# First round of the x-ring pipeline unrolled ahead of the loops on the load queue and the Vector engine

A Trainium2 kernel in raw Bass, reviewed for correctness before it was run.

## The reference

~~~python
import numpy as np
import jax
import jax.numpy as jnp
def _softmax(x, axis=-1):
    return jax.nn.softmax(x, axis=axis)
def _gelu(x):
    return jax.nn.gelu(x, approximate=True)
def _silu(x):
    return jax.nn.silu(x)
def _sigmoid(x):
    return jax.nn.sigmoid(x)
def _layernorm(x, axis=-1, eps=1e-05):
    m = jnp.mean(x, axis=axis, keepdims=True)
    v = jnp.var(x, axis=axis, keepdims=True)
    return (x - m) / jnp.sqrt(v + eps)
def _scatter_add(tgt, idx, src, axis=0):
    return tgt.at[idx].add(src)
def _segment_sum(src, seg, n):
    return jax.ops.segment_sum(src, seg, n)
kernel_name = 'mk_rec_standalone_d1_rec_r8_c2b940'
def setup_inputs(seed: int=0):
    np.random.seed(seed)
    _w = jnp.asarray
    def _rec_inputs():
        import jax
        import jax.numpy as jnp
        _rk = jax.random.key(seed)
        r_x = jax.random.randint(jax.random.fold_in(_rk, 1), (1024, 20000), 0, 2, jnp.int32)
        return r_x
    r_x = _rec_inputs()
    def _L0_rec_setup():
        import jax, jax.numpy as jnp
        import numpy as np
        B, F, D = (1024, 20000, 16)
        key = jax.random.key(seed)
        k1, k2, k3 = jax.random.split(key, 3)
        x = jax.random.randint(k1, (B, F), 0, 2, dtype=jnp.int32)
        emb_w = jax.random.normal(k2, (F, D), dtype=jnp.float32) * 0.05
        bias_w = jax.random.normal(k3, (F, 1), dtype=jnp.float32) * 0.05
        g_bias = jnp.zeros((), dtype=jnp.float32)
        return {'x': x, 'emb_w': emb_w, 'bias_w': bias_w, 'g_bias': g_bias}
    _L0_rec_all = _L0_rec_setup()
    _L0_rec_in = {k: v for k, v in _L0_rec_all.items() if k in ('emb_w', 'bias_w', 'g_bias')}
    del _L0_rec_all
    return {'r_x': r_x, 'L0_rec_emb_w': _L0_rec_in['emb_w'], 'L0_rec_bias_w': _L0_rec_in['bias_w'], 'L0_rec_g_bias': _L0_rec_in['g_bias']}
def reference(r_x, L0_rec_emb_w, L0_rec_bias_w, L0_rec_g_bias):
    import jax
    import jax.numpy as jnp
    def _L0_rec_ref(x, emb_w, bias_w, g_bias):
        import jax, jax.numpy as jnp
        import numpy as np
        B, F, D = (1024, 20000, 16)
        mask = (x > 0).astype(emb_w.dtype)
        ev = mask @ emb_w
        rowsq = jnp.sum(emb_w * emb_w, axis=1)
        sum_sq = mask @ rowsq
        second = 0.5 * (jnp.sum(ev * ev, axis=-1) - sum_sq)
        linear = g_bias + mask @ bias_w
        return linear + second[:, None]
    y = _L0_rec_ref(r_x, L0_rec_emb_w, L0_rec_bias_w, L0_rec_g_bias)
    return y
_drawn_inputs = setup_inputs
def setup_inputs(seed=0):
    import zlib
    import numpy as np
    out = dict(_drawn_inputs(seed))
    spreads = {}
    factors = {}
    for name, (base, spread) in spreads.items():
        noise = np.random.default_rng([zlib.crc32(name.encode()), seed]).standard_normal(out[name].shape)
        drawn = base * np.exp(spread * noise) if base else spread * noise
        out[name] = jnp.asarray(drawn.astype(out[name].dtype))
    for name, factor in factors.items():
        out[name] = (out[name] * factor).astype(out[name].dtype)
    return out
~~~

## The kernel before

This version passed the check below.

~~~python
from contextlib import ExitStack
import concourse.bass as bass
from concourse import mybir
BATCH, FEATURES, DIM = 1024, 20000, 16
P = 128
TILES = FEATURES // P
REST = FEATURES - TILES * P
GROUPS = BATCH // P
COLS = DIM + 1
PARTS = 3
X_SLOTS = 6
MASK_SLOTS = 3
PIECE = 4
ROUNDS = 6
TAIL = [4, 4, 2, 1, 1]
def fm_kernel(nc, x_t, emb, bias, g, out):
    fp32, bf16, i32 = mybir.dt.float32, mybir.dt.bfloat16, mybir.dt.int32
    ALU = mybir.AluOpType
    AX_X = mybir.AxisListType.X
    assert ROUNDS * X_SLOTS * PIECE + sum(TAIL) == TILES and len(TAIL) <= X_SLOTS
    assert X_SLOTS % MASK_SLOTS == 0
    USES = X_SLOTS // MASK_SLOTS
    x_main = x_t[0:TILES * P, :].rearrange("(p t) b -> p t b", t=TILES)
    x_rest = x_t[TILES * P:FEATURES, :]
    emb_main = emb[0:TILES * P, :].rearrange("(p t) d -> p t d", t=TILES)
    emb_rest = emb[TILES * P:FEATURES, :]
    bias_main = bias[0:TILES * P, :].rearrange("(p t) o -> p (t o)", t=TILES)
    bias_rest = bias[TILES * P:FEATURES, :]
    ctx = ExitStack()
    with ctx:
        def sb(name, shape, dt):
            return ctx.enter_context(nc.sbuf_tensor(name, shape, dt))
        def sem(name):
            return ctx.enter_context(nc.semaphore(name))
        x_ring = [sb(f"x_ring{s}", [P, PIECE, BATCH], i32) for s in range(X_SLOTS)]
        masks = [sb(f"masks{m}", [P, PIECE, BATCH], bf16) for m in range(MASK_SLOTS)]
        x_rem = sb("x_rem", [REST, BATCH], i32)
        mask_rem = sb("mask_rem", [REST + 1, BATCH], bf16)
        emb_raw = sb("emb_raw", [P, TILES + 1, DIM], fp32)
        emb_left = sb("emb_left", [P, TILES + 1, DIM], fp32)
        lin_raw = sb("lin_raw", [P, TILES + 1], fp32)
        half_sq = sb("half_sq", [P, TILES + 1], fp32)
        lin = sb("lin", [P, TILES + 1], fp32)
        lin_left = sb("lin_left", [P, TILES + 1], fp32)
        weights = sb("weights", [P, TILES + 1, PARTS, COLS], bf16)
        sums = sb("sums", [P, GROUPS, COLS], fp32)
        y = sb("y", [P, GROUPS], fp32)
        acc = ctx.enter_context(nc.psum_tensor("acc", [P, GROUPS, 512], fp32))
        s_blank = sem("s_blank")
        s_ones = sem("s_ones")
        s_w = sem("s_w")
        s_xrem = sem("s_xrem")
        s_prep = sem("s_prep")
        s_maskrem = sem("s_maskrem")
        s_x = [sem(f"s_x{s}") for s in range(X_SLOTS)]
        s_mask = [sem(f"s_mask{s}") for s in range(X_SLOTS)]
        s_used = [sem(f"s_used{m}") for m in range(MASK_SLOTS)]
        s_acc = sem("s_acc")
        s_fin = sem("s_fin")
        s_y = sem("s_y")
        s_out = sem("s_out")
        W_LOADS = 5
        block = ctx.enter_context(nc.Block())
        @block.sync
        def _(sp):
            sp.dma_start(emb_raw[:, 0:TILES, :], emb_main).then_inc(s_w, 16)
            sp.dma_start(lin_raw[:, 0:TILES], bias_main).then_inc(s_w, 16)
            sp.dma_start(x_rem[:, :], x_rest).then_inc(s_xrem, 16)
            with sp.Fori(0, ROUNDS) as r:
                for s in range(X_SLOTS):
                    sp.wait_ge(s_mask[s], r)
                    sp.dma_start(x_ring[s][:, :, :],
                                 x_main[:, bass.ds((r * X_SLOTS + s) * PIECE, PIECE), :]).then_inc(s_x[s], 16)
            t = ROUNDS * X_SLOTS * PIECE
            for s, n in enumerate(TAIL):
                sp.wait_ge(s_mask[s], ROUNDS)
                sp.dma_start(x_ring[s][:, 0:n, :], x_main[:, t:t + n, :]).then_inc(s_x[s], 16)
                t += n
            sp.wait_ge(s_y, 1)
            sp.dma_start(out, y[:, :]).then_inc(s_out, 16)
            sp.wait_ge(s_out, 16)
        @block.scalar
        def _(act):
            act.wait_ge(s_blank, 2)
            act.dma_start(emb_raw[0:REST, TILES, :], emb_rest).then_inc(s_w, 16)
            act.dma_start(lin_raw[0:REST, TILES:TILES + 1], bias_rest).then_inc(s_w, 16)
            act.dma_start(lin_raw[REST:REST + 1, TILES:TILES + 1], g).then_inc(s_w, 16)
        @block.gpsimd
        def _(pool):
            nc.gpsimd.memset(emb_raw[:, TILES, :], 0.0).then_inc(s_blank, 1)
            nc.gpsimd.memset(lin_raw[:, TILES:TILES + 1], 0.0).then_inc(s_blank, 1)
            pool.wait_ge(s_blank, 2)
            nc.gpsimd.memset(mask_rem[REST:REST + 1, :], 1.0).then_inc(s_ones, 1)
        @block.vector
        def _(dve):
            steps = [0]
            def done(ins):
                steps[0] += 1
                ins.then_inc(s_prep, 1)
                dve.wait_ge(s_prep, steps[0])
            dve.wait_ge(s_w, 16 * W_LOADS)
            done(nc.vector.tensor_tensor(emb_left[:, :, :], emb_raw[:, :, :], emb_raw[:, :, :], ALU.mult))
            done(nc.vector.tensor_reduce(half_sq[:, :], emb_left[:, :, :], AX_X, ALU.add))
            done(nc.vector.scalar_tensor_tensor(lin[:, :], half_sq[:, :], -0.5, lin_raw[:, :], ALU.mult, ALU.add))
            for whole, left, c0, c1 in ((emb_raw[:, :, :], emb_left[:, :, :], 0, DIM),
                                        (lin[:, :].unsqueeze(2), lin_left[:, :].unsqueeze(2), DIM, COLS)):
                high, mid, low = (weights[:, :, part, c0:c1] for part in range(PARTS))
                done(nc.vector.tensor_copy(high, whole))
                done(nc.vector.tensor_tensor(left, whole, high, ALU.subtract))
                done(nc.vector.tensor_copy(mid, left))
                done(nc.vector.tensor_tensor(low, left, mid, ALU.subtract))
            dve.wait_ge(s_xrem, 16)
            nc.vector.tensor_scalar(mask_rem[0:REST, :], x_rem[:, :], 0.0, None, ALU.is_gt).then_inc(s_maskrem, 1)
            with dve.Fori(0, ROUNDS) as r:
                for s in range(X_SLOTS):
                    m = s % MASK_SLOTS
                    dve.wait_ge(s_x[s], (r + 1) * 16)
                    dve.wait_ge(s_used[m], r * USES + s // MASK_SLOTS)
                    nc.vector.tensor_scalar(masks[m][:, :, :], x_ring[s][:, :, :], 0.0, None,
                                            ALU.is_gt).then_inc(s_mask[s], 1)
            for s, n in enumerate(TAIL):
                m = s % MASK_SLOTS
                dve.wait_ge(s_x[s], (ROUNDS + 1) * 16)
                dve.wait_ge(s_used[m], ROUNDS * USES + s // MASK_SLOTS)
                nc.vector.tensor_scalar(masks[m][:, 0:n, :], x_ring[s][:, 0:n, :], 0.0, None,
                                        ALU.is_gt).then_inc(s_mask[s], 1)
            dve.wait_ge(s_acc, 1)
            parts = acc[:, :, 0:PARTS * COLS].rearrange("p j (k c) -> p j c k", c=COLS)
            nc.vector.tensor_reduce(sums[:, :, :], parts, AX_X, ALU.add).then_inc(s_fin, 1)
            dve.wait_ge(s_fin, 1)
            ev = sums[:, :, 0:DIM]
            nc.vector.scalar_tensor_tensor(ev, ev, 0.5, ev, ALU.mult, ALU.mult).then_inc(s_fin, 1)
            dve.wait_ge(s_fin, 2)
            nc.vector.tensor_reduce(y[:, :], sums[:, :, :], AX_X, ALU.add).then_inc(s_y, 1)
        @block.tensor
        def _(pe):
            PREP_STEPS = 11
            def products(mask, w, start=False, stop=False):
                for j in range(GROUPS):
                    last = nc.tensor.matmul(acc[:, j, 0:PARTS * COLS], mask[:, j * P:(j + 1) * P], w,
                                            start=start, stop=stop)
                return last
            pe.wait_ge(s_prep, PREP_STEPS)
            pe.wait_ge(s_maskrem, 1)
            pe.wait_ge(s_ones, 1)
            products(mask_rem[:, :], weights[0:REST + 1, TILES, :, :].rearrange("p k c -> p (k c)"), start=True)
            with pe.Fori(0, ROUNDS) as r:
                for s in range(X_SLOTS):
                    m = s % MASK_SLOTS
                    pe.wait_ge(s_mask[s], r + 1)
                    for i in range(PIECE):
                        t = (r * X_SLOTS + s) * PIECE + i
                        w = weights[:, bass.ds(t, 1), :, :].rearrange("p t k c -> p (t k c)")
                        last = products(masks[m][:, i, :], w)
                    last.then_inc(s_used[m], 1)
            t = ROUNDS * X_SLOTS * PIECE
            for s, n in enumerate(TAIL):
                m = s % MASK_SLOTS
                pe.wait_ge(s_mask[s], ROUNDS + 1)
                for i in range(n):
                    last = products(masks[m][:, i, :], weights[:, t, :, :].rearrange("p k c -> p (k c)"),
                                    stop=(t == TILES - 1))
                    t += 1
                if t < TILES:
                    last.then_inc(s_used[m], 1)
            last.then_inc(s_acc, 1)
def kernel(r_x, L0_rec_emb_w, L0_rec_bias_w, L0_rec_g_bias):
    import numpy as np
    import concourse.bacc as bacc
    from concourse.bass_utils import run_bass_kernel_spmd
    x = np.asarray(r_x).reshape(P, GROUPS, FEATURES)
    arrays = {
        "x_t": np.ascontiguousarray(x.transpose(2, 1, 0)).reshape(FEATURES, BATCH),
        "emb": np.ascontiguousarray(L0_rec_emb_w),
        "bias": np.ascontiguousarray(L0_rec_bias_w),
        "g": np.ascontiguousarray(L0_rec_g_bias).reshape(1, 1),
    }
    nc = bacc.Bacc("TRN2", target_bir_lowering=False, num_devices=1)
    ins = [nc.dram_tensor(name, a.shape, mybir.dt.from_np(a.dtype), kind="ExternalInput").ap()
           for name, a in arrays.items()]
    out = nc.dram_tensor("y_out", (P, GROUPS), mybir.dt.float32, kind="ExternalOutput").ap()
    fm_kernel(nc, *ins, out)
    r = run_bass_kernel_spmd(nc, [arrays], core_ids=[0])
    return r.results[0]["y_out"].reshape(BATCH, 1)
~~~

## The change

The kernel streams a transposed 0/1 matrix through six SBUF slots, turns each slot into a bf16 mask on VectorE, and accumulates mask-by-weight products in eight PSUM banks. The change writes round 0 as straight-line code on the sync queue and on VectorE, so the first six loads go out with static addresses and without the waits that are trivially met. The hardware loops on those two engines then cover rounds 1 to 5. TensorE keeps its six-round loop, and the tail is untouched.

~~~diff
--- before.py
+++ after.py
@@ -65,9 +65,11 @@
         def _(sp):
             sp.dma_start(emb_raw[:, 0:TILES, :], emb_main).then_inc(s_w, 16)
             sp.dma_start(lin_raw[:, 0:TILES], bias_main).then_inc(s_w, 16)
             sp.dma_start(x_rem[:, :], x_rest).then_inc(s_xrem, 16)
-            with sp.Fori(0, ROUNDS) as r:
+            for s in range(X_SLOTS):
+                sp.dma_start(x_ring[s][:, :, :], x_main[:, s * PIECE:(s + 1) * PIECE, :]).then_inc(s_x[s], 16)
+            with sp.Fori(1, ROUNDS) as r:
                 for s in range(X_SLOTS):
                     sp.wait_ge(s_mask[s], r)
                     sp.dma_start(x_ring[s][:, :, :],
                                  x_main[:, bass.ds((r * X_SLOTS + s) * PIECE, PIECE), :]).then_inc(s_x[s], 16)
@@ -110,9 +112,16 @@
                 done(nc.vector.tensor_copy(mid, left))
                 done(nc.vector.tensor_tensor(low, left, mid, ALU.subtract))
             dve.wait_ge(s_xrem, 16)
             nc.vector.tensor_scalar(mask_rem[0:REST, :], x_rem[:, :], 0.0, None, ALU.is_gt).then_inc(s_maskrem, 1)
-            with dve.Fori(0, ROUNDS) as r:
+            for s in range(X_SLOTS):
+                m = s % MASK_SLOTS
+                dve.wait_ge(s_x[s], 16)
+                if s >= MASK_SLOTS:
+                    dve.wait_ge(s_used[m], s // MASK_SLOTS)
+                nc.vector.tensor_scalar(masks[m][:, :, :], x_ring[s][:, :, :], 0.0, None,
+                                        ALU.is_gt).then_inc(s_mask[s], 1)
+            with dve.Fori(1, ROUNDS) as r:
                 for s in range(X_SLOTS):
                     m = s % MASK_SLOTS
                     dve.wait_ge(s_x[s], (r + 1) * 16)
                     dve.wait_ge(s_used[m], r * USES + s // MASK_SLOTS)
~~~

## The check

The check is the build for the chip, then a run in the instruction-level simulator with its race detector on. The run must end, and the outputs must be finite and agree with the reference within bounds. The ways it can end:

A. it passes
B. a data race: two accesses to the same memory (SBUF, PSUM or DRAM) that nothing orders, a PSUM bank conflict among them
C. a semaphore race: a wait that different increments can meet, or an increment or clear that is not ordered with a wait and can change what the wait sees
D. deadlock or hang: instructions wait on each other for ever, whether the build finds the cycle, the simulator stops, or the run times out
E. NaN or inf turns up in an output or on the way
F. wrong values: finite, but they differ from the reference by more than the check allows
G. a read of memory that was never written or still holds another tile's data, or an access out of bounds
H. the build refuses the kernel: no space, an operand or instruction that the hardware rules do not allow, or a check of the builder such as low-precision accumulation
I. the chip stops the program with an error

## The review, before the run

**Loop coverage.** `Fori(0, ROUNDS)` ran r = 0..5. The peeled block covers r = 0 and `Fori(1, ROUNDS)` covers r = 1..5, so each x slot still gets 6 loads and 6 mask writes before the tail. This reads `Fori` as (start, end). A (start, count) reading would run r up to 6 and reach tile (36+5)·4 = 164, past 156. The name and the old call fit (start, end), but this argument is the least trusted point.

**x_ring[s].** SP writes it by DMA and VectorE reads it.
- The six peeled loads go to fresh, distinct buffers, so they need no wait.
- Load r = 1 sits behind `sp.wait_ge(s_mask[s], r)`, which is `s_mask[s] >= 1`. That count comes from the peeled `tensor_scalar` that read the slot.
- The tail load waits for `s_mask[s] >= 6`, and six increments exist by then: one peeled and five in the loop.

**s_x[s].**
- The peeled wait is 16. Loop waits are (r+1)·16 = 32..96, and the tail wait is 112.
- Increments are 16 peeled, 80 in the loop and 16 in the tail, 112 in all for slots 0–4. Slot 5 ends at 96 with no tail use.
- The Trainium skill's DMA page warns that two DMAs in flight on one semaphore can fill each other's count. Here load k+1 on a slot is issued only after VectorE has consumed load k, so one is in flight per semaphore.

**masks[m].** VectorE writes and TensorE reads; slots s and s+3 share a buffer.
- The peeled writes for s = 0..2 are first writes, so no release is needed.
- For s = 3..5 the code waits `dve.wait_ge(s_used[m], s // MASK_SLOTS)`, which is 1. TensorE raises it with `last.then_inc(s_used[m], 1)` after s = 0..2 of its r = 0.
- At r = 1 the waits are 2 and 3. TensorE has made two increments per m after its r = 0, and the third follows slot s = m of r = 1.
- The tail waits are 12 for s = 0..2 and 13 for s = 3, 4. TensorE supplies 12 from its loop, and 13 for m = 0 and 1 from tail pieces 0 and 1.
- These are the thresholds of the old formula with r = 0.

**s_mask[s] at TensorE.** The unchanged loop waits for r+1 = 1..6, and the tail waits for 7. VectorE gives 1 + 5 + 1. Only VectorE increments it, in program order.

**Deadlock.**
- SP's peeled loads depend on nothing.
- VectorE's first masks need preparation and those loads. Preparation needs the five `s_w` loads, which wait only for the two memsets.
- TensorE needs 11 `s_prep` steps (3 + 4 + 4), `s_maskrem` and `s_ones`, all produced before or independently of the ring.
- VectorE s = 3 needs TensorE s = 0, whose mask is already issued. There is no cycle.

**Addresses and shapes.**
- Peeled slices `x_main[:, s * PIECE:(s + 1) * PIECE, :]` cover tiles 0..23, the same tiles the dynamic slice gave at r = 0.
- The loop covers 24..143 and the tail 144..155 (4+4+2+1+1 = 12).
- The source is [128, 4, 1024] int32 and so is the slot. Tail piece 0 already uses this static form.

**Uninitialised reads.** Full pieces are loaded before full pieces are masked. Tail matmuls read only `0:n` of a mask. `mask_rem` has 32 computed rows and row 32 set to 1.0. Column `TILES` of `emb_raw` and `lin_raw` is zeroed before its partial loads.

**PSUM.** Each group j owns one 2 KiB bank and opens with `start=True` in the remainder product. The PSUM page's rule about two open groups in one bank is not touched. VectorE reads only after `s_acc`, which follows the last matmul.

**Space and numerics.** No allocation changed; SBUF use stays near 165 KiB per partition. The three-way bf16 split, the product order and the final reductions are as before.

Every suspicion inside the changed lines closes on an unchanged threshold.

A 0.94, B 0.01, C 0.01, D 0.01, E 0.003, F 0.007, G 0.005, H 0.01, I 0.005

Forecast: A

## The result

The version passed the check.

## Which parts matter

Each of these was run through the same check:

- the change without its part at lines 69 to 69 (from `with sp.Fori(0, ROUNDS) as r:`) of the kernel before: passed the check
- the change without its part at lines 114 to 114 (from `with dve.Fori(0, ROUNDS) as r:`) of the kernel before: passed the check

## Why

The change keeps each engine's sequence of working steps and every threshold that can block. It only writes round 0 without the loop register. The two runs with a part left out fit this: the peeled load queue passed against the old VectorE loop, and the old load queue passed against the peeled VectorE code. Neither half needs the other.

**What the peel removed.** At r = 0 the old load loop waited for `s_mask[s] >= 0`, and the old VectorE loop waited for `s_used[m] >= 0` at s = 0..2. A count of zero is met at the start, so those waits ordered nothing. The six slots and three mask buffers are untouched then, apart from each buffer's own first write.

**Mask buffers at s = 3..5.** This is the riskiest place inside the peel, because slots s and s + 3 share `masks[m]`. The line `dve.wait_ge(s_used[m], s // MASK_SLOTS)`, kept under `if s >= MASK_SLOTS`, waits for 1. TensorE supplies that with `last.then_inc(s_used[m], 1)` after the last of the 4 × 8 matmuls that read the buffer. Had the peel dropped every `s_used` wait as trivial, slot 3's write would have had nothing to hold it behind those reads. That slip is not run.

**Ring slots from round 1.** The loop load at r = 1 waits for `s_mask[s] >= 1`. The peeled `tensor_scalar` on that slot raises that count when it completes, so the refill comes after the read.

**Loop counts.** `Fori(1, ROUNDS)` must give r = 1..5.
- `s_x[s]` then reaches 16 + 5·16 = 96 before the tail, and the tail wait of 112 needs the tail load.
- `s_mask[s]` reaches 1 + 5 = 6. The tail load waits for 6, and TensorE's tail waits for 7.
- `s_used[m]` reaches 12 from TensorE's six rounds, which the first tail pieces wait for.

If the second argument were a count, a sixth trip at r = 6 would load from tile 36·4 = 144 and reach past tile 155 at s = 3. VectorE would also add a mask that TensorE's tail would take for its own. In either mixed run the two engines would then have gone through different numbers of rounds, seven with the peel and six without. All three versions passed, so (start, end) is the reading that fits.

**Keeping r, not rebasing it.** The loop bodies use r as an absolute round in `(r * X_SLOTS + s) * PIECE`, `(r + 1) * 16` and `r * USES + s // MASK_SLOTS`. A loop written as 0..4 after the peel would have reloaded tiles 0..23 with a wait of zero, while VectorE might still be reading the slots. Leaving `Fori(0, ROUNDS)` in place after the peel would have had the same zero wait. Both slips are not run.

**One load in flight per semaphore.** The Trainium skill's DMA page says two DMAs in flight on one semaphore can satisfy a wait before the earlier one has landed. Here each slot has its own `s_x[s]`, and its next load follows the mask of its previous one. The peel issues six loads back to back, but on six semaphores.

**Numbers.** Tiles 0..23 come from static slices and are the tiles the dynamic slice gave at r = 0. The weights, the matmul order and the final reductions are unchanged.

The evidence does not show whether the peel saves time. No run removes a wait that can block, so those waits are supported by the code alone.

## On a chip

The simulator pass leaves open whether starting the first six loads without the loop gains anything on a chip, and how the loops and loads overlap in real time; nothing shown measures that. The arrival order of the six early loads should not matter, because each has its own semaphore and its reader waits for the full 16; that rests on the code and on the Trainium skill's DMA page about completion counts.

## The review in hindsight

The forecast was right. The deciding step was the comparison of thresholds: "These are the thresholds of the old formula with r = 0." Together with the increment totals 1 + 5 + 1 for `s_mask` and 16 + 80 + 16 for `s_x`, and with the check that the peeled slices cover tiles 0..23 as the dynamic slice did at r = 0, it shows that each engine still makes the same sequence of accesses.

The review rightly put least trust in the arguments of `Fori`. It worked out the other reading to tile 164 and then leaned on the name and the old call. The old call `Fori(0, ROUNDS)` cannot tell an end from a count, since both give six trips, so that support was weaker than it was made to sound. The runs settle the point.

One small looseness: the five `s_w` loads do not all wait for the memsets. The two on the sync queue wait for nothing, and the three on the scalar queue wait for `s_blank`. The deadlock argument does not change.

## What to carry to other kernels

When the first round of a hardware loop is peeled, put r = 0 into every wait of the old body. A `wait_ge` that comes out as zero orders nothing and can go; a wait that is nonzero inside the first round, as on a buffer shared by two slots, must stay unless something else orders the same accesses. Then check that the remaining loop keeps the absolute round number, because addresses and thresholds are built from it, and add the peeled increments to the loop's before comparing with the tail's waits. In this kernel each engine's sequence of accesses and blocking waits is unchanged, and the two partial runs passed with the peel on one engine and not on the other.
